# A change to a kernel

A Trainium2 kernel in raw Bass. Each change is traced through the code before it is run; then its result is given, and at the end why.

## The inputs

From the reference program:

~~~python
kernel_name = 'mk_metaformer_d4_conv_nchw256_r4_406051'
~~~

The reference program's inputs, by name, type and shape:

~~~text
x: float32 [8, 64, 16, 16]
L0_conv_Wq: float32 [64, 64]
L0_conv_bq: float32 [64]
L0_conv_Wk: float32 [64, 64]
L0_conv_bk: float32 [64]
L0_conv_Wv: float32 [128, 64]
L0_conv_bv: float32 [128]
L0_conv_Wf: float32 [64, 64]
L0_conv_bf: float32 [64]
L0_conv_bn_gamma: float32 [64]
L0_conv_bn_beta: float32 [64]
L0_conv_bn_mean: float32 [64]
L0_conv_bn_var: float32 [64]
L0_ffn_router_w: float32 [8, 64]
L0_ffn_w1: float32 [8, 64, 64]
L0_ffn_b1: float32 [8, 64]
L0_ffn_w2: float32 [8, 64, 64]
L0_ffn_b2: float32 [8, 64]
L1_conv_qkv_w: float32 [192, 64]
L1_conv_qkv_b: float32 [192]
L1_conv_fc_w: float32 [4, 4]
L1_conv_fc_b: float32 [4]
L1_conv_ln_g: float32 [16]
L1_conv_ln_b: float32 [16]
L1_conv_proj_w: float32 [64, 64]
L1_conv_proj_b: float32 [64]
L1_ffn_gate_w: float32 [64, 16]
L1_ffn_gate_b: float32 [16]
L1_ffn_w1: float32 [16, 64, 128]
L1_ffn_w2: float32 [16, 64, 128]
L1_ffn_w3: float32 [16, 128, 64]
L2_conv_phi_w: float32 [24, 256]
L2_conv_phi_b: float32 [24]
L2_conv_rms_w: float32 [256]
L2_conv_alpha_pre: float32 [1]
L2_conv_alpha_post: float32 [1]
L2_conv_alpha_res: float32 [1]
L2_conv_conv_w: float32 [64, 64, 3, 3]
L2_conv_conv_b: float32 [64]
L2_ffn_router_w: float32 [8, 64]
L2_ffn_w1: float32 [8, 64, 64]
L2_ffn_b1: float32 [8, 64]
L2_ffn_w2: float32 [8, 64, 64]
L2_ffn_b2: float32 [8, 64]
L3_conv_codebook: float32 [256, 64]
L3_ffn_gate_w: float32 [64, 8]
L3_ffn_gate_b: float32 [8]
L3_ffn_W1: float32 [8, 64, 128]
L3_ffn_b1: float32 [8, 128]
L3_ffn_W2: float32 [8, 128, 64]
L3_ffn_b2: float32 [8, 64]
~~~

## The kernel

This version passes the check below. Parts that the changes do not touch are left out, as marked.

~~~python
import concourse.bass as bass
from concourse import mybir
from contextlib import ExitStack
B, C, H, W = 8, 64, 16, 16
P = 128
NT = B * H * W // P
HALF = NT // 2
NPIX = H * W
DILS = (1, 2, 4, 8)
PADX = 8
CODES = 256
EPS_C, EPS_T = 1e-6, 1e-5
MOE = [dict(E=8, D2=64, act="gelu", skip=True, norm=True, swiglu=False),
       dict(E=16, D2=128, act="silu", skip=False, norm=True, swiglu=True),
       dict(E=8, D2=64, act="gelu", skip=True, norm=True, swiglu=False),
       dict(E=8, D2=128, act="gelu", skip=False, norm=False, swiglu=False)]
PACKS = {
    "x": [("xT", P, NT * C)],
    "c0": [("wqkv", P, 256), ("bqkv", P, 256), ("ident", P, P), ("headmask", P, 128),
           ("headmean", P, P), ("blockmask", P, 16), ("wf", P, 64), ("bf", P, 64), ("bng", P, 64), ("bnb", P, 64),
           ("bnm", P, 64), ("bnv", P, 64)],
    "c1": [("xR", P, NT * C)],
# ... lines 23 to 34 left out
STAGED = ("m0", "m1", "m2", "m3")
WSCALE = 64.0
CSCALE = 16.0
SPREAD = [0, 2]
DIRECT = [1, 3]
SPLIT = [("c0", "wqkv"), ("r", "rw0"), ("m0", "w1_0"), ("m0", "w2_0"), ("l1", "qkvw"), ("r", "rw1"), ("m1", "w1_1"),
         ("m1", "wu_1"), ("m1", "w2_1"), ("l2", "convw"), ("r", "rw2"), ("m2", "w1_2"), ("m2", "w2_2"), ("l2", "cbT"),
         ("r", "rw3"), ("m3", "w1_3"), ("m3", "w2_3")]
SPLIT_COLS = 512
PACK_OF = {name: pk for pk, name in SPLIT}
HIGHS = ["wqkv", "w1_1", "wu_1", "w2_1", "rw0", "w1_0", "w2_0", "qkvw", "rw1", "rw2", "w1_2", "w2_2", "rw3", "w1_3",
         "convw", "cbT", "w2_3"]
POOL_LOWS = ["wqkv", "w1_1", "wu_1", "convw", "cbT", "w2_3"]
VEC_LOWS = [name for name in HIGHS if name not in POOL_LOWS]
HALF_PACK = [("identh", P, P), ("rowshift", P, 3 * P), ("sel0", 16, 4 * P), ("sel3", 16, 8 * P)]
def pack_columns(spec):
    at, where = 0, {}
    for name, rows, cols in spec:
        where[name] = (at, rows, cols)
        at += cols
    return where, at
def metaformer(nc: bass.Bass, dram, codebook, out):
    fp32, fp16, i32, u32 = mybir.dt.float32, mybir.dt.float16, mybir.dt.int32, mybir.dt.uint32
    ALU = mybir.AluOpType
    ACT = mybir.ActivationFunctionType
    AX = mybir.AxisListType.X
    ctx = ExitStack()
    with ctx:
        def sb(name, shape, dt=fp32):
            return ctx.enter_context(nc.sbuf_tensor(name, shape, dt))
        def sem(name):
            return ctx.enter_context(nc.semaphore(name))
        packs, K = {}, {}
        kvx_mem = sb("kvx_mem", [P, 3 * (NT + 2 * PADX) * 2 * C])
        staged_at = NT * 256
        for pk, spec in PACKS.items():
            where, width = pack_columns(spec)
            if pk in STAGED:
                packs[pk] = kvx_mem[:, staged_at:staged_at + width]
                staged_at += width
            else:
                packs[pk] = sb("pack_" + pk, [P, width])[:, :]
            for name, (at, rows, cols) in where.items():
# ... lines 78 to 82 left out
        WH, WL = {}, {}
        for _, name in SPLIT + [("", "mix"), ("", "projs")]:
            cols = K[name].shape[1] if name in K else 64
            WH[name] = sb(name + "_high", [P, cols], fp16)[:, :]
            WL[name] = sb(name + "_low", [P, cols], fp16)[:, :]
# ... lines 88 to 160 left out
        DEPTH = 8
        HIGH_LAG, LOW_LAG, LAG, PLAIN_LAG = 2, 3, 5, 3
        ring = DEPTH * 512
        g = kvx_mem[:, 0:ring].rearrange("p (a c) -> p a c", a=DEPTH)
        gw = kvx_mem[:, ring:2 * ring].rearrange("p (a c) -> p a c", a=DEPTH)
        gh = kvx_mem[:, 2 * ring:5 * ring // 2].bitcast(fp16).rearrange("p (a c) -> p a c", a=DEPTH)
        gl = kvx_mem[:, 5 * ring // 2:3 * ring].bitcast(fp16).rearrange("p (a c) -> p a c", a=DEPTH)
        b2low = sb("b2low", [16, 65])
        b2both = sb("b2both", [16, 64], fp16)
        bank = [ctx.enter_context(nc.psum_tensor(f"bank{i}", [P, 512], fp32)) for i in range(8)]
        loaded = {pk: sem("loaded_" + pk) for pk in packs}
        S = {n: sem(n) for n in (
            "vec_step src_ready high_ready low_ready halves_T chan_act chan_vec weight_scaled weight_high weight_low_pool weight_low_vec "
            "consts_set qkv_out qkv_in sq_ready qk_normed q_T q_chan kv_out kv_sq "
            "norm_begun kvn_out heads_ready gate_out gmax_ready gexp_ready gated wf_in wf_out "
            "logits_out sub_ready exp_ready comb_ready comb_T comb_act comb_vec b2_ready "
            "h_out act_out cb_out weighted out_added routed b2_both base_ready unit_high unit_low_vec unit_low_pool second_out acc_in "
            "logit_product logit_summed value_product tap_row_summed kv1_out kv1_in shift_out shift_in att_sub att_exp mix_set mix_out pb_out pbias_in "
            "cent_ready fsq_ready proj_out "
            "pads_set stack_T stack_act xsum_ready pool_out phis_ready poolT_in co_out cz_ready "
            "ce_ready post_ready bias_added conv_out conv_scaled conv_added cb_sq norm_out norm_set z_squared zz_ready dot_out nd_ready max_ready idx_ready gathered0 gathered1 gathered2 gathered3 stored").split()}
        block = ctx.enter_context(nc.Block())
        chunks = 4
        SPL = ["ln0", "ln1", "ln2", "stk", "fln", "ln3", "ln4", "ln5", "ln6", "ln7"]
        TRN = [x for x in SPL if x != "ln4"]
        units = [m["E"] * m["D2"] // P for m in MOE]
        first_unit = [chunks * sum(units[:m]) for m in range(4)]
        def spreads(m):
            return chunks * sum(units[a] for a in SPREAD if a < m)
        def added_before(m):
            return chunks * sum(units[a] for a in DIRECT if a < m)
        def low_on_pool(m, k):
            return MOE[m]["swiglu"] or k % 2 == 1
        def lows(m, k, pool):
            before = sum(low_on_pool(a, b) == pool for a in range(m) for b in range(chunks * units[a]))
            return before + sum(low_on_pool(m, b) == pool for b in range(k + 1))
        AFTER_MOE = ("ln2", "ln4", "ln6")
        LOGIT_ORDER = [(r, i) for r in (1, 0, 2) for i in range(4)]
        SUMMED_BY_TENSOR = 0
        SHIFTS = [(i, r) for r in (0, 2) for i in range(4)]
        slots = [big[:, 768 * n:768 * n + 768] for n in range(6)] + \
                [pool_prod[:, 768 * n:768 * n + 768] for n in range(3)]
        logit_slots = [slots[4 + n % 4] for n in range(4)] + slots[0:4] + [slots[4 + n % 4] for n in range(4)]
        def taps(r, i, a, c0, c1):
            first = kvx[:, r, PADX - DILS[i]:PADX - DILS[i] + NT, a, c0:c1]
            (part, parts), (tile, tiles), (one, cols) = first.ap
            return bass.AP(first.tensor, first.offset,
                           [[part, parts], [DILS[i] * tile, 3], [tile, tiles], [one, cols]])
        @block.sync
        def _(sp):
            for pk in ("x", "r", "m1", "l2", "m3"):
                sp.dma_start(packs[pk], dram[pk]).then_inc(loaded[pk], 16)
            for c in range(chunks):
                sp.wait_ge(S["out_added"], added_before(3) + units[3] * (c + 1))
                t = slice(4 * c, 4 * c + 4)
                sp.dma_start(out[:, t, :], res[:, t, :]).then_inc(S["stored"], 16)
            sp.wait_ge(S["stored"], 16 * chunks)
        @block.gpsimd
        def _(pool):
            def scale_weights(names):
                for name in names:
                    pool.wait_ge(loaded[PACK_OF[name]], 16)
                    nc.gpsimd.tensor_scalar(K[name], K[name], WSCALE, 1.0, ALU.mult, ALU.mult)\
                        .then_inc(S["weight_scaled"], 1)
            def weight_lows(names):
                for name in names:
                    pool.wait_ge(S["weight_high"], HIGHS.index(name) + 1)
                    cols = K[name].shape[1]
                    for at in range(0, cols, SPLIT_COLS):
                        part = slice(at, min(at + SPLIT_COLS, cols))
                        last = nc.gpsimd.tensor_tensor(WL[name][:, part], K[name][:, part], WH[name][:, part],
                                                       ALU.subtract)
                    last.then_inc(S["weight_low_pool"], 1)
            nc.gpsimd.memset(zrow[:, :], 0.0).then_inc(S["consts_set"], 1)
            nc.gpsimd.memset(probe[:, :], 0.0).then_inc(S["consts_set"], 1)
            nc.gpsimd.memset(minus[:, :], -WSCALE / 2).then_inc(S["consts_set"], 1)
            scale_weights(["wqkv"])
            weight_lows(["wqkv"])
            scale_weights(["w1_1", "wu_1"])
            weight_lows(["w1_1", "wu_1"])
            scale_weights(["convw", "cbT", "w2_3"])
            pool.wait_ge(S["gexp_ready"], 4)
            weight_lows(["convw", "cbT", "w2_3"])
            def with_skip(m):
                pool.wait_ge(S["src_ready"], chunks * (SPL.index(f"ln{2 * m + 1}") + 1))
                nc.gpsimd.tensor_tensor(base[:, :, :], res[:, :, :], xn[:, :, :], ALU.add).then_inc(S["base_ready"], 1)
            def unit_lows(m):
                for k in range(chunks * units[m]):
                    if low_on_pool(m, k):
                        n = first_unit[m] + k
                        pool.wait_ge(S["unit_high"], n + 1)
                        nc.gpsimd.tensor_tensor(gl[:, n % DEPTH, :], gw[:, n % DEPTH, :], gh[:, n % DEPTH, :],
                                                ALU.subtract).then_inc(S["unit_low_pool"], 1)
            def plain_lows():
                pool.wait_ge(S["routed"], 1)
                for k in range(chunks * units[3]):
                    if low_on_pool(3, k):
                        n = first_unit[3] + k
                        pool.wait_ge(S["unit_high"], n + 1)
                        nc.gpsimd.tensor_tensor(gl[:, n % DEPTH, :], g[:, n % DEPTH, :], gh[:, n % DEPTH, :],
                                                ALU.subtract).then_inc(S["unit_low_pool"], 1)
            with_skip(0)
            unit_lows(0)
            pool.wait_ge(S["second_out"], chunks * units[0])
            for x in (0, PADX + NT):
                nc.gpsimd.memset(kvx[:, :, x:x + PADX, :, :].rearrange("p r x a c -> p r (x a c)"), 0.0)\
                    .then_inc(S["pads_set"], 1)
            unit_lows(1)
            nc.gpsimd.tensor_tensor(cb2, K["cbT"], K["cbT"], ALU.mult).then_inc(S["cb_sq"], 1)
            pool.wait_ge(S["post_ready"], 1)
            nc.gpsimd.tensor_tensor(base[:, :, :], res[:, :, :],
                                    cbs[:, :].unsqueeze(1).broadcast_to([P, NT, C]), ALU.add)\
                .then_inc(S["bias_added"], 1)
            pool.wait_ge(S["bias_added"], 1)
            pool.wait_ge(S["conv_scaled"], 2)
            nc.gpsimd.tensor_tensor(base[:, :, :], base[:, :, :], fx[:, :, :], ALU.add).then_inc(S["conv_added"], 1)
            with_skip(2)
            unit_lows(2)
            for x in range(NT):
                pool.wait_ge(S["idx_ready"], x + 1)
                nc.gpsimd.indirect_dma_start(
                    out=zq[:, x, :], out_offset=None, in_=codebook,
                    in_offset=bass.IndirectOffsetOnAxis(ap=ix8[:, x, 0:1], axis=0))\
                    .then_inc(S[f"gathered{x // 4}"], 16)
            plain_lows()
        @block.scalar
        def _(act):
            for pk in ("c0", "half", "c1", "m0", "l1", "m2"):
                act.dma_start(packs[pk], dram[pk]).then_inc(loaded[pk], 16)
            def high(name, c, src=xn):
                act.wait_ge(S["src_ready"], chunks * SPL.index(name) + c + 1)
                nc.scalar.activation(xt[:, 4 * c:4 * c + 4, 0, :], src[:, 4 * c:4 * c + 4, :], ACT.Copy)\
                    .then_inc(S["high_ready"], 1)
            def split(name, between=None):
                src = {"stk": stk, "fln": fx}.get(name, xn)
                for c in range(2 if name in AFTER_MOE else 0, chunks):
                    high(name, c, src)
                if between:
                    between()
                if name in TRN:
                    act.wait_ge(S["halves_T"], 2 * TRN.index(name) + 1)
                    nc.scalar.activation(xs[:, 0:1024], bank[6][:, :].bitcast(fp16), ACT.Copy)\
                        .then_inc(S["chan_act"], 1)
            def load_table(function):
                act.wait_ge(S["consts_set"], 2)
                nc.scalar.activation(probe[:, 1:2], probe[:, 0:1], function)
            def moe(m):
                cfg = MOE[m]
                E = cfg["E"]
                for h in range(2):
                    act.wait_ge(S["sub_ready"], 2 * m + h + 1)
                    t = slice(HALF * h, HALF * h + HALF)
                    nc.scalar.activation(rp[:, t, 0:E], rl[:, t, 0:E], ACT.Exp).then_inc(S["exp_ready"], 1)
                load_table(ACT.Silu if cfg["swiglu"] else ACT.Gelu)
                if m in SPREAD:
                    act.wait_ge(S["comb_T"], 2 * SPREAD.index(m) + 1)
                    nc.scalar.activation(cT[0:2 * E, 0:1024], bank[4][0:2 * E, :].bitcast(fp16), ACT.Copy)\
                        .then_inc(S["comb_act"], 1)
                N = chunks * units[m]
                if m == 3:
                    for k in range(N):
                        n = first_unit[m] + k
                        act.wait_ge(S["h_out"], n + 1)
                        if n >= DEPTH:
                            act.wait_ge(S["second_out"], n - DEPTH + 1)
                        for dst, done in ((g, "act_out"), (gh, "unit_high")):
                            nc.scalar.activation(dst[:, n % DEPTH, :], bank[k % 4][:, :], ACT.Gelu,
                                                 bias=K["b1_3"][:, k % units[m]:k % units[m] + 1],
                                                 scale=1 / WSCALE).then_inc(S[done], 1)
                    return
                for k in range(N + LAG + 1):
                    n = first_unit[m] + k
                    if k == N + 3:
                        high(f"ln{2 * m + 2}", 0)
                        high(f"ln{2 * m + 2}", 1)
                    if k < N:
                        act.wait_ge(S["h_out"], n + 1)
                        if n >= DEPTH:
                            act.wait_ge(S["second_out"], n - DEPTH + 1)
                        if cfg["swiglu"]:
                            nc.scalar.activation(g[:, n % DEPTH, :], bank[k % 2][:, :], ACT.Silu, scale=1 / WSCALE)\
                                .then_inc(S["act_out"], 1)
                        else:
                            nc.scalar.activation(g[:, n % DEPTH, :], bank[k % 4][:, :], ACT.Gelu,
                                                 bias=K[f"b1_{m}"][:, k % units[m]:k % units[m] + 1],
                                                 scale=1 / WSCALE).then_inc(S["act_out"], 1)
                    if HIGH_LAG <= k < N + HIGH_LAG:
                        n -= HIGH_LAG
                        act.wait_ge(S["weighted"], n + 1)
                        nc.scalar.activation(gh[:, n % DEPTH, :], gw[:, n % DEPTH, :], ACT.Copy)\
                            .then_inc(S["unit_high"], 1)
            def weight_high(name):
                if name in POOL_LOWS:
                    act.wait_ge(S["weight_scaled"], POOL_LOWS.index(name) + 1)
                else:
                    act.wait_ge(loaded[PACK_OF[name]], 16)
                nc.scalar.activation(WH[name], K[name], ACT.Copy, scale=1.0 if name in POOL_LOWS else WSCALE)\
                    .then_inc(S["weight_high"], 1)
            def square(n):
                act.wait_ge(S["qkv_in"], n + 1)
                nc.scalar.activation(big[:, 256 * n:256 * n + 256].rearrange("p (t c) -> p t c", c=P),
                                     qkv[:, 2 * n:2 * n + 2, 0:P], ACT.Square).then_inc(S["sq_ready"], 1)
# ... lines 363 to 423 left out
            def squares(h):
                nc.scalar.activation(fq[:, 8 * h:8 * h + 8, :], xn[:, 8 * h:8 * h + 8, :], ACT.Square)\
                    .then_inc(S["z_squared"], 1)
# ... lines 427 to 438 left out
        def _(dve):
            V = nc.vector
            steps = [0]
            def seq(ins):
                steps[0] += 1
                ins.then_inc(S["vec_step"], 1)
                dve.wait_ge(S["vec_step"], steps[0])
            def bc(ap, n):
                return ap.unsqueeze(len(ap.shape)).broadcast_to(list(ap.shape) + [n])
            def row(ap, n):
                return ap.unsqueeze(1).broadcast_to([ap.shape[0], n] + list(ap.shape[1:]))
            def rsqrt(dst, src, n):
                bits = seed[:, 0:n]
                seq(V.tensor_scalar(bits, src.bitcast(i32), 1, None, ALU.arith_shift_right))
                seq(V.tensor_scalar(dst.bitcast(i32), bits, -1.0, float(0x5F1FFFF9), ALU.mult, ALU.add))
                tmp, part = bits.bitcast(fp32), step_part[:, 0:n]
                seq(V.scalar_tensor_tensor(tmp, dst, -0.703952253, dst, ALU.mult, ALU.mult))
                seq(V.tensor_tensor(tmp, tmp, src, ALU.mult))
                seq(V.scalar_tensor_tensor(dst, tmp, 1.68191391, dst, ALU.add, ALU.mult))
                V.scalar_tensor_tensor(tmp, dst, -1.0, dst, ALU.mult, ALU.mult)
                seq(V.tensor_scalar_mul(part, dst, 3.0 / 8))
                seq(V.tensor_tensor(tmp, tmp, src, ALU.mult))
                seq(V.scalar_tensor_tensor(tmp, tmp, 10.0 / 3, tmp, ALU.add, ALU.mult))
                seq(V.scalar_tensor_tensor(dst, tmp, 5.0, part, ALU.add, ALU.mult))
            def low(name, c, src=xn):
                t = slice(4 * c, 4 * c + 4)
                dve.wait_ge(S["high_ready"], chunks * SPL.index(name) + c + 1)
                V.tensor_tensor(xt[:, t, 1, :], src[:, t, :], xt[:, t, 0, :], ALU.subtract)\
                    .then_inc(S["low_ready"], 1)
            def split(name):
                src = {"stk": stk, "fln": fx}.get(name, xn)
                for c in range(2 if name in AFTER_MOE else 0, chunks):
                    low(name, c, src)
                if name in TRN:
                    dve.wait_ge(S["halves_T"], 2 * TRN.index(name) + 2)
                    V.tensor_copy(xs[:, 1024:2048], bank[7][:, :].bitcast(fp16)).then_inc(S["chan_vec"], 1)
            def stats(src, x0, x1, eps, signal=False):
                for x in range(x0, x1):
                    last = V.bn_stats(bst[:, x, :], src[:, x, :])
                    if x == x0 and signal:
                        last.then_inc(S["norm_begun"], 1)
                seq(last)
# ... lines 481 to 488 left out
            def normed(src, x0, x1):
                seq(V.tensor_tensor(xn[:, x0:x1, :], src[:, x0:x1, :], bc(mean[:, x0:x1], C), ALU.subtract))
                for x in range(x0, x1, 4):
                    V.tensor_tensor(xn[:, x:x + 4, :], xn[:, x:x + 4, :], bc(rstd[:, x:x + 4], C), ALU.mult)\
                        .then_inc(S["src_ready"], 1)
            def code_distance(h):
                t = slice(8 * h, 8 * h + 8)
                dve.wait_ge(S["z_squared"], h + 1)
                seq(V.tensor_reduce(zz[:, t], fq[:, t, :], AX, ALU.add))
                V.tensor_scalar_mul(zz[:, t], zz[:, t], -1.0).then_inc(S["zz_ready"], 1)
            def ln(s, src, eps):
                x0 = 8 if f"ln{s}" in AFTER_MOE else 0
                stats(src, x0, NT, eps, signal=True)
                rsqrt(rstd[:, x0:NT], veps[:, x0:NT], NT - x0)
                normed(src, x0, NT)
                dve.wait_ge(S["src_ready"], chunks * SPL.index(f"ln{s}") + chunks)
                if s == 6:
                    code_distance(0)
                split(f"ln{s}")
            def alternate(ins):
                steps[0] += 1
                ins.then_inc(S["vec_step"], 1)
                dve.wait_ge(S["vec_step"], steps[0] - 1)
            def routing(m):
                cfg = MOE[m]
                E = cfg["E"]
                rank = row(K["rank8" if E == 8 else "rank16"], HALF)
                halves = (slice(0, HALF), slice(HALF, NT))
                A = [[a[:, t, 0:E] for a in (rl, rp, rk, o1, o2)] for t in halves]
                D = [[a[:, t] for a in rm] for t in halves]
                dve.wait_ge(S["logits_out"], m + 1)
                logits = bank[5][:, 0:NT * E].rearrange("p (t e) -> p t e", e=E)
                for (L, _, _, _, _), t in zip(A, halves):
                    if f"gb{m}" in K:
                        alternate(V.scalar_tensor_tensor(L, logits[:, t, :], 1 / WSCALE, row(K[f"gb{m}"], HALF),
                                                         ALU.mult, ALU.add))
                    else:
                        alternate(V.tensor_scalar_mul(L, logits[:, t, :], 1 / WSCALE))
                for (L, _, _, _, _), d in zip(A, D):
# ... lines 528 to 558 left out
                if cfg["norm"]:
                    for (_, Ex, _, _, _), d in zip(A, D):
                        alternate(V.tensor_reduce(d[5], Ex, AX, ALU.add))
                    if m != 1:
                        for d in D:
                            alternate(V.scalar_tensor_tensor(d[1], d[1], 1e-12, d[5], ALU.mult, ALU.max))
                total = 5 if m == 1 else 1
                for d in D:
                    alternate(V.reciprocal(d[2], d[total]))
                if m in DIRECT:
                    out_scale = 1 / (WSCALE * CSCALE) if cfg["swiglu"] else 1 / WSCALE
                    for (_, Ex, _, _, _), d in zip(A, D):
                        last = V.scalar_tensor_tensor(Ex, Ex, out_scale, bc(d[2], E), ALU.mult, ALU.mult)
                        if m == 3 and d is D[1]:
                            last.then_inc(S["routed"], 1)
                            dve.wait_ge(S["routed"], 1)
                        else:
                            alternate(last)
                    dve.wait_ge(S["vec_step"], steps[0])
                    return
                for (_, Ex, _, _, _), d in zip(A, D):
                    alternate(V.tensor_tensor(Ex, Ex, bc(d[2], E), ALU.mult))
# ... lines 581 to 592 left out
            def moe(m):
                cfg = MOE[m]
                routing(m)
                U = units[m]
                N = chunks * U
                if cfg["swiglu"]:
                    gated_units(m)
                    return
                if m == 3:
                    plain_units(m)
                    return
                for k in range(N + LAG + 1):
                    n = first_unit[m] + k
                    if k < N:
                        dve.wait_ge(S["act_out"], n + 1)
                        src = g[:, n % DEPTH, :]
                        dve.wait_ge(S["cb_out"], spreads(m) + k + 1)
                        V.tensor_tensor(gw[:, n % DEPTH, :], src, bank[4 + k % 2][:, :], ALU.mult)\
                            .then_inc(S["weighted"], 1)
                    if LOW_LAG <= k < N + LOW_LAG and not low_on_pool(m, k - LOW_LAG):
                        n -= LOW_LAG
                        dve.wait_ge(S["unit_high"], n + 1)
                        V.tensor_tensor(gl[:, n % DEPTH, :], gw[:, n % DEPTH, :], gh[:, n % DEPTH, :],
                                        ALU.subtract).then_inc(S["unit_low_vec"], 1)
                    if k == N and m < 3:
                        rsqrt(rstd[:, 0:8], veps[:, 0:8], 8)
                        normed(res, 0, 8)
                    if k == N + LAG and m < 3:
                        low(f"ln{2 * m + 2}", 0)
                        low(f"ln{2 * m + 2}", 1)
                    if k == LAG + 2 * U + 1 and m < 3:
                        dve.wait_ge(S["acc_in"], SPREAD.index(m) * chunks + 2)
                        stats(res, 0, 8, EPS_C)
                    if k > LAG and (k - LAG) % U == 0:
                        c = (k - LAG) // U - 1
                        dve.wait_ge(S["second_out"], first_unit[m] + U * (c + 1))
                        src = base if cfg["skip"] else res
                        if cfg["skip"]:
                            dve.wait_ge(S["base_ready"], m // 2 + 1)
# ... lines 632 to 636 left out
            def add_output(m, j):
                U = units[m]
                c, e = j // U, j % U
                dve.wait_ge(S["second_out"], first_unit[m] + j + 1)
                if j >= 1:
                    dve.wait_ge(S["out_added"], added_before(m) + j)
                for t in range(4):
                    x = 4 * c + t
                    last = V.scalar_tensor_tensor(res[:, x, :], bank[4 + j % 4][:, 64 * t:64 * t + 64],
                                                  rp[:, x, e:e + 1], res[:, x, :], ALU.mult, ALU.add)
                last.then_inc(S["out_added"], 1)
            def gated_units(m):
                U, N, n0 = units[m], chunks * units[m], first_unit[m]
                for k in range(N + LAG + 1):
                    if k < N:
                        dve.wait_ge(S["act_out"], n0 + k + 1)
                        V.scalar_tensor_tensor(gw[:, (n0 + k) % DEPTH, :], g[:, (n0 + k) % DEPTH, :], CSCALE / WSCALE,
                                               bank[2 + k % 2][:, :], ALU.mult, ALU.mult).then_inc(S["weighted"], 1)
                    j = k - LAG
                    if 0 <= j < N:
                        add_output(m, j)
                    if k == LAG + 2 * U + 1:
                        dve.wait_ge(S["out_added"], added_before(m) + 2 * U + 2)
                        stats(res, 0, 8, EPS_C)
                    if k == N:
                        rsqrt(rstd[:, 0:8], veps[:, 0:8], 8)
                        normed(res, 0, 8)
                    if k == N + LAG:
                        low(f"ln{2 * m + 2}", 0)
                        low(f"ln{2 * m + 2}", 1)
                dve.wait_ge(S["out_added"], added_before(m) + N)
            def plain_units(m):
                N, n0 = chunks * units[m], first_unit[m]
                for k in range(N + PLAIN_LAG):
                    if k < N and not low_on_pool(m, k):
                        n = n0 + k
                        dve.wait_ge(S["unit_high"], n + 1)
                        V.tensor_tensor(gl[:, n % DEPTH, :], g[:, n % DEPTH, :], gh[:, n % DEPTH, :],
                                        ALU.subtract).then_inc(S["unit_low_vec"], 1)
                    if k >= PLAIN_LAG:
                        add_output(m, k - PLAIN_LAG)
            dve.wait_ge(loaded["x"], 16)
            ln(0, K["xT"].rearrange("p (t c) -> p t c", c=C), EPS_C)
            def weight_lows(names):
                for name in names:
                    dve.wait_ge(S["weight_high"], HIGHS.index(name) + 1)
                    V.scalar_tensor_tensor(WL[name], K[name], WSCALE, WH[name], ALU.mult, ALU.subtract)\
                        .then_inc(S["weight_low_vec"], 1)
            dve.wait_ge(loaded["c0"], 16)
            for n in range(8):
                dve.wait_ge(S["qkv_out"], n + 1)
                V.scalar_tensor_tensor(qkv[:, 2 * n:2 * n + 2, :],
                                       bank[n % 4][:, :].rearrange("p (t c) -> p t c", c=256), 1 / WSCALE,
                                       row(K["bqkv"], 2), ALU.mult, ALU.add).then_inc(S["qkv_in"], 1)
                if n in (4, 6, 7):
                    n0, n1 = {4: (0, 3), 6: (3, 6), 7: (6, 8)}[n]
                    dve.wait_ge(S["sq_ready"], n1)
                    last = V.tensor_reduce(veps[:, 4 * n0:4 * n1],
                                           big[:, 256 * n0:256 * n1].rearrange("p (t c) -> p t c", c=64), AX, ALU.add)
            seq(last)
            seq(V.tensor_scalar(veps[:, 0:32], veps[:, 0:32], 1.0 / 64, 1e-8, ALU.mult, ALU.add))
            rsqrt(ms[:, :], veps[:, 0:32], 32)
            qk = qkv[:, :, 0:P].rearrange("p t (a c) -> p t a c", a=2)
            rq = ms[:, :].rearrange("p (t a) -> p t a", a=2)
            for a, dst in ((1, qk[:, :, 1, :]), (0, q1[:, :, :])):
                for t in (slice(0, HALF), slice(HALF, NT)):
                    V.tensor_tensor(dst[:, t, :], qk[:, t, a, :], bc(rq[:, t, a], 64), ALU.mult)\
                        .then_inc(S["qk_normed"], 1)
            seq(V.tensor_scalar_add(small[:, :], K["bnv"], 1e-5))
# ... lines 706 to 794 left out
            for n, (r, i) in enumerate(LOGIT_ORDER):
# ... lines 796 to 801 left out
                if r == SUMMED_BY_TENSOR:
                    last.then_inc(S["logit_product"], 1)
                else:
                    seq(last)
                    seq(V.tensor_reduce(bank[r][:, 96 * i:96 * i + 96], product.rearrange("p (g c) -> p g c", c=8), AX,
# ... lines 807 to 823 left out
            def outputs_in(i):
                dve.wait_ge(S["tap_row_summed"], 3 * i + 3)
                V.tensor_tensor(s3[:, i, :, :, :],
                                bank[2 + i][:, 0:256].rearrange("p (x h c) -> p x h c", h=2, c=8),
                                bc(total[:, i, :, :], 8), ALU.mult)
            for i in range(4):
                for r in range(3):
                    if i == 0:
                        dve.wait_ge(S["att_exp"], r + 1)
                    m = 3 * i + r
                    product = slots[m % 6] if i < 3 else slots[6 + r]
                    if 6 <= m < 9:
                        dve.wait_ge(S["tap_row_summed"], m - 5)
# ... lines 837 to 845 left out
                if i == 0:
                    seq(V.tensor_reduce(ls[:, :].rearrange("p (i g) -> p i g", i=4),
                                        le[:, :, :, :].rearrange("p i t g -> p i g t"), AX, ALU.add))
                    seq(V.reciprocal(ls[:, :], ls[:, :]))
                else:
                    outputs_in(i - 1)
            seq(V.tensor_reduce(stk[:, :, 48:64], pool_prod[:, :].rearrange("p (t x c) -> p x c t", t=9, c=16), AX,
# ... lines 853 to 911 left out
            M = hx[:, 8:24].rearrange("p (a b) -> p a b", b=4)
            MT = hx[:, 8:24].rearrange("p (a b) -> p b a", b=4)
            for step in range(40):
                v = M if step % 2 == 0 else MT
                total = V.tensor_reduce(rs4[:, :], v, AX, ALU.add)
                if step == 0:
# ... lines 918 to 960 left out
        def _(pe):
            T = nc.tensor
            ident = K["ident"]
            def transposed(name):
                for j in range(2):
                    if name in AFTER_MOE:
                        pe.wait_ge(S["acc_in"], chunks * SPREAD.index(AFTER_MOE.index(name)) + 3 + j)
                    for x in range(8):
                        if x % 4 == 0:
                            pe.wait_ge(S["low_ready"], chunks * SPL.index(name) + 2 * j + x // 4 + 1)
                        mm = T.transpose(bank[6 + j][:, :].bitcast(fp16)[:, P * x:P * x + P],
                                         xt[:, 8 * j + x, :, :].rearrange("p a c -> p (a c)"), K["identh"])
                    mm.then_inc(S["halves_T"], 1)
            def chan_ready(name):
                pe.wait_ge(S["chan_act"], TRN.index(name) + 1)
                pe.wait_ge(S["chan_vec"], TRN.index(name) + 1)
            def project(dst, x, name):
                T.matmul(dst, xs[:, P * x:P * x + P], WH[name], start=True, stop=False)
                return T.matmul(dst, xs[:, P * x:P * x + P], WL[name], start=False, stop=True)
            def keep_warm(n, unused=7):
                for _ in range(n):
                    T.matmul(bank[unused][:, :], xs[:, 0:P], xs[:, 0:512], start=True, stop=True)
            def warm_for_norm(s, n):
                pe.wait_ge(S["norm_begun"], s + 1)
                keep_warm(n, unused=2)
            def split_weights(name):
                if name in POOL_LOWS:
                    pe.wait_ge(S["weight_low_pool"], POOL_LOWS.index(name) + 1)
                else:
                    pe.wait_ge(S["weight_low_vec"], VEC_LOWS.index(name) + 1)
            def moe(m):
                cfg = MOE[m]
                E, U = cfg["E"], units[m]
                sel = K["sel3" if m == 3 else "sel0"]
                N = chunks * U
                n0 = first_unit[m]
                ahead = 0 if cfg["swiglu"] else 1
                early_units = 2 if cfg["swiglu"] else 4
                def first(k):
                    n, c, un = n0 + k, k // U, k % U
                    hb = 2 if cfg["swiglu"] else 4
                    if k >= hb:
                        pe.wait_ge(S["unit_high" if m == 3 else "act_out"], n - hb + 1)
                    if cfg["swiglu"] and k >= 2:
                        pe.wait_ge(S["weighted"], n - 1)
                    x = xs[:, 512 * c:512 * c + 512]
                    names = [(f"w1_{m}", bank[k % hb])] + ([("wu_1", bank[2 + k % 2])] if cfg["swiglu"] else [])
                    for name, dst in names:
                        T.matmul(dst[:, :], WH[name][:, P * un:P * un + P], x, start=True, stop=False)
                        mm = T.matmul(dst[:, :], WL[name][:, P * un:P * un + P], x, start=False, stop=True)
                    mm.then_inc(S["h_out"], 1)
                def spread(k):
                    n, c, un = n0 + k, k // U, k % U
                    if k >= 2:
                        pe.wait_ge(S["weighted"], n - 1)
                    T.matmul(bank[4 + k % 2][:, :], sel[:, P * un:P * un + P], cT[0:2 * E, 512 * c:512 * c + 512],
                             start=True, stop=True).then_inc(S["cb_out"], 1)
                def second(k):
                    n, c, un = n0 + k, k // U, k % U
                    out_bank = bank[4 + k % 4 if m in DIRECT else 6 + c % 2]
                    if m in DIRECT and k >= 4:
                        pe.wait_ge(S["out_added"], added_before(m) + k - 3)
                    if m == 3:
                        T.matmul(out_bank[:, 0:256], sel[:, P * un:P * un + P],
                                 b2both[:, :].unsqueeze(1).broadcast_to([16, 4, 64]),
                                 start=True, stop=False, skip_group_check=True)
                    if un == 0 and m in SPREAD:
                        if SPREAD.index(m) * chunks + c >= 2:
                            pe.wait_ge(S["acc_in"], SPREAD.index(m) * chunks + c - 1)
                        for t in range(4):
                            for b in range(2):
                                T.matmul(out_bank[:, 64 * t:64 * t + 64],
                                         cT[0:2 * E, 512 * c + P * t:512 * c + P * t + P], b2s[:, b, :],
                                         start=(t == 0 and b == 0), stop=False, skip_group_check=True)
                    pe.wait_ge(S["unit_high"], n + 1)
                    for part, a in ((gh, 0), (gl, 1)):
                        if a == 1:
                            on_pool = low_on_pool(m, k)
                            pe.wait_ge(S["unit_low_pool" if on_pool else "unit_low_vec"], lows(m, k, on_pool))
                        for t in range(4):
                            for b, w in ((0, WH), (1, WL)):
                                mm = T.matmul(out_bank[:, 64 * t:64 * t + 64],
                                              part[:, n % DEPTH, P * t:P * t + P],
                                              w[f"w2_{m}"][:, 64 * un:64 * un + 64],
                                              start=(cfg["swiglu"] and t == 0 and a == 0 and b == 0),
                                              stop=(a == 1 and (m in DIRECT or un == U - 1)),
                                              skip_group_check=True)
                    mm.then_inc(S["second_out"], 1)
                chan_ready(f"ln{2 * m + 1}")
                split_weights(f"w2_{m}")
                for x in range(NT):
                    mm = project(bank[5][:, E * x:E * x + E], x, f"rw{m}")
                mm.then_inc(S["logits_out"], 1)
                for k in range(early_units):
                    first(k)
                keep_warm(12)
                if m in SPREAD:
                    for j in range(2):
                        pe.wait_ge(S["comb_ready"], 2 * SPREAD.index(m) + j + 1)
                        for x in range(8):
                            mm = T.transpose(bank[4 + j][0:2 * E, :].bitcast(fp16)[:, P * x:P * x + P],
                                             c2[:, 8 * j + x, 0:2 * E], K["identh"])
                        mm.then_inc(S["comb_T"], 1)
                    keep_warm(6)
# ... lines 1065 to 1067 left out
                if m == 3:
                    pe.wait_ge(S["b2_both"], 1)
                    for k in range(N + PLAIN_LAG - 1):
                        if early_units <= k + ahead < N:
                            first(k + ahead)
                        if k >= PLAIN_LAG - 1:
                            second(k - PLAIN_LAG + 1)
                    return
                for k in range(N + LAG):
                    if early_units <= k + ahead < N:
                        first(k + ahead)
                    if k < N and m in SPREAD:
                        spread(k)
                    if k >= LAG:
# ... lines 1082 to 1095 left out
            for j in range(4):
                if j % 2 == 0:
                    pe.wait_ge(S["qk_normed"], j // 2 + 1)
                for e in range(2):
                    for h in range(2):
                        tt = 2 * (2 * j + e) + h
                        mm = T.matmul(bank[4][64 * h:64 * h + 64, P * j:P * j + P], qkv[:, tt, 64:128],
                                      qkv[:, tt, 128:256], start=(j == 0 and e == 0), stop=(j == 3 and e == 1),
                                      skip_group_check=True)
            mm.then_inc(S["kv_out"], 1)
# ... lines 1106 to 1165 left out
            for m in range(9):
                pe.wait_ge(S["value_product"], m + 1)
                for s in range(3):
                    mm = T.matmul(bank[2 + m // 3][:, 0:256], ident, slots[m % 6][:, 256 * s:256 * s + 256],
                                  start=(m % 3 == 0 and s == 0), stop=(m % 3 == 2 and s == 2))
                mm.then_inc(S["tap_row_summed"], 1)
            for name, weight, done in (("stk", "mix", "mix_out"), ("fln", "projs", "proj_out")):
                if name == "stk":
                    keep_warm(8, unused=5)
                else:
                    pe.wait_ge(S["fsq_ready"], 1)
                    keep_warm(12, unused=2)
                transposed(name)
                chan_ready(name)
                for x in range(NT):
                    mm = project(bank[x // 8][:, 64 * (x % 8):64 * (x % 8) + 64], x, weight)
                mm.then_inc(S[done], 1)
            warm_for_norm(3, 20)
            transposed("ln3")
# ... lines 1185 to 1208 left out
            for h in range(2):
                T.matmul(bank[h][:, :], zrow[:, 0:P], zrow[:, :], start=True, stop=False, skip_group_check=True)
            for x in range(NT):
                pe.wait_ge(S["stack_act"], x + 1)
                for x0, x1 in ((max(x - 1, 0), min(x + 2, 8)), (max(x - 1, 8), min(x + 2, NT))):
                    if x0 >= x1:
                        continue
                    dst = bank[x0 // 8][:, 64 * (x0 % 8):64 * (x0 % 8) + 64 * (x1 - x0)]
                    for r in range(3):
                        for w in (WH, WL):
                            taps = w["convw"][:, 192 * r + 64 * (x0 - x + 1):192 * r + 64 * (x1 - x + 1)]
                            mm = T.matmul(dst, stack[:, r, x, :], taps, start=False, stop=(x == NT - 1),
                                          skip_group_check=True)
                if x in (8, NT - 1):
# ... lines 1223 to 1231 left out
            for n in range(8):
                if n >= 4:
                    pe.wait_ge(S["nd_ready"], 2 * (n - 3))
                for x in (2 * n, 2 * n + 1):
                    dst = bank[n % 4][:, 256 * (x % 2):256 * (x % 2) + 256]
                    for a in range(2):
                        T.matmul(dst, minus[:, :], code_norm[:, a, :], start=(a == 0), stop=False)
                    for w in (WH, WL):
                        mm = T.matmul(dst, xs[:, P * x:P * x + P], w["cbT"], start=False, stop=(w is WL))
                mm.then_inc(S["dot_out"], 1)
            warm_for_norm(7, 16)
            transposed("ln7")
            moe(3)
def kernel(**inputs):
# ... lines 1246 to 1288 left out
    parts["lng"] = np.tile(v["L1_conv_ln_g"], 8)[:, None]
    parts["lnb"] = np.broadcast_to(np.tile(v["L1_conv_ln_b"], 8)[:, None], (P, P))
# ... lines 1291 to 1305 left out
    for name, E, per, size in (("sel0", 8, 2, 1.0), ("sel3", 8, 1, 1.0)):
        expert = np.arange(E // per * P) // (P // per)
        parts[name] = (np.tile(np.arange(E), 2)[:, None] == expert[None, :]) * size
    def pack(spec, dtype):
        where, width = pack_columns(spec)
        a = np.zeros((P, width), dtype)
        for name, (at, rows, cols) in where.items():
            a[0:rows, at:at + cols] = parts[name].astype(dtype) if dtype != np.float32 else parts[name]
        return a
    nc = bacc.Bacc("TRN2", target_bir_lowering=False, num_devices=1)
    arrays, dram = {}, {}
    for pk, spec in PACKS.items():
# ... lines 1318 to 1320 left out
    for name, a in arrays.items():
        dram[name[3:]] = nc.dram_tensor(name, a.shape, mybir.dt.from_np(a.dtype), kind="ExternalInput").ap()
    codebook = dram.pop("codebook")
    out = nc.dram_tensor("out_tokens", (P, NT, C), mybir.dt.float32, kind="ExternalOutput").ap()
    metaformer(nc, dram, codebook, out)
    r = run_bass_kernel_spmd(nc, [arrays], core_ids=[0])
    tokens = r.results[0]["out_tokens"]
    return tokens.reshape(B, H, W, C).transpose(0, 3, 1, 2)
~~~

## The check

Each version is built for the chip and then run in the instruction-level simulator with its race detector on. The run must end, and the outputs must be finite and agree with the reference within bounds. A version can fail by a data race, a semaphore race, a deadlock, NaN or inf, wrong values, a read of memory that it has not written, or a refusal by the build. The simulator fills memory that was never written with NaN and refuses most reads of bytes that still belong to an earlier tile.

## Change 1, to the kernel above

~~~diff
--- before.py
+++ after.py
@@ -194,6 +194,11 @@
         def lows(m, k, pool):
             before = sum(low_on_pool(a, b) == pool for a in range(m) for b in range(chunks * units[a]))
             return before + sum(low_on_pool(m, b) == pool for b in range(k + 1))
+        def high_on_vector(k):
+            return k % 4 == 2
+        def highs_by_scalar(k):
+            return highs_before_last + sum(not high_on_vector(a) for a in range(k + 1))
+        highs_before_last = first_unit[3]
         AFTER_MOE = ("ln2", "ln4", "ln6")
         LOGIT_ORDER = [(r, i) for r in (1, 0, 2) for i in range(4)]
         SUMMED_BY_TENSOR = 0
@@ -256,7 +261,7 @@
                 for k in range(chunks * units[3]):
                     if low_on_pool(3, k):
                         n = first_unit[3] + k
-                        pool.wait_ge(S["unit_high"], n + 1)
+                        pool.wait_ge(S["unit_high"], highs_by_scalar(k))
                         nc.gpsimd.tensor_tensor(gl[:, n % DEPTH, :], g[:, n % DEPTH, :], gh[:, n % DEPTH, :],
                                                 ALU.subtract).then_inc(S["unit_low_pool"], 1)
             with_skip(0)
@@ -323,7 +328,7 @@
                         act.wait_ge(S["h_out"], n + 1)
                         if n >= DEPTH:
                             act.wait_ge(S["second_out"], n - DEPTH + 1)
-                        for dst, done in ((g, "act_out"), (gh, "unit_high")):
+                        for dst, done in ((g, "act_out"), (gh, "unit_high"))[:1 if high_on_vector(k) else 2]:
                             nc.scalar.activation(dst[:, n % DEPTH, :], bank[k % 4][:, :], ACT.Gelu,
                                                  bias=K["b1_3"][:, k % units[m]:k % units[m] + 1],
                                                  scale=1 / WSCALE).then_inc(S[done], 1)
@@ -670,7 +675,11 @@
                 for k in range(N + PLAIN_LAG):
                     if k < N and not low_on_pool(m, k):
                         n = n0 + k
-                        dve.wait_ge(S["unit_high"], n + 1)
+                        if high_on_vector(k):
+                            dve.wait_ge(S["act_out"], n + 1)
+                            seq(V.tensor_copy(gh[:, n % DEPTH, :], g[:, n % DEPTH, :]))
+                        else:
+                            dve.wait_ge(S["unit_high"], highs_by_scalar(k))
                         V.tensor_tensor(gl[:, n % DEPTH, :], g[:, n % DEPTH, :], gh[:, n % DEPTH, :],
                                         ALU.subtract).then_inc(S["unit_low_vec"], 1)
                     if k >= PLAIN_LAG:
@@ -1000,7 +1009,11 @@
                     n, c, un = n0 + k, k // U, k % U
                     hb = 2 if cfg["swiglu"] else 4
                     if k >= hb:
-                        pe.wait_ge(S["unit_high" if m == 3 else "act_out"], n - hb + 1)
+                        if m == 3:
+                            pe.wait_ge(S["act_out"], n - hb + 1)
+                            pe.wait_ge(S["unit_high"], highs_by_scalar(k - hb))
+                        else:
+                            pe.wait_ge(S["act_out"], n - hb + 1)
                     if cfg["swiglu"] and k >= 2:
                         pe.wait_ge(S["weighted"], n - 1)
                     x = xs[:, 512 * c:512 * c + 512]
@@ -1032,7 +1045,10 @@
                                 T.matmul(out_bank[:, 64 * t:64 * t + 64],
                                          cT[0:2 * E, 512 * c + P * t:512 * c + P * t + P], b2s[:, b, :],
                                          start=(t == 0 and b == 0), stop=False, skip_group_check=True)
-                    pe.wait_ge(S["unit_high"], n + 1)
+                    if m == 3 and high_on_vector(k):
+                        pe.wait_ge(S["unit_low_vec"], lows(m, k, False))
+                    else:
+                        pe.wait_ge(S["unit_high"], highs_by_scalar(k) if m == 3 else n + 1)
                     for part, a in ((gh, 0), (gl, 1)):
                         if a == 1:
                             on_pool = low_on_pool(m, k)
~~~

### Trace

1. The diff, hunk by hunk.
- Hunk 1 adds `high_on_vector(k)`, `highs_by_scalar(k)` and `highs_before_last = first_unit[3]`.
- Hunk 2 (Pool, `plain_lows`) changes the `unit_high` wait value.
- Hunk 3 (scalar, m == 3) drops the `gh` activation and its `unit_high` increment for k % 4 == 2.
- Hunk 4 (vector, `plain_units`): for those k it waits on `act_out`, copies `g` to `gh` under `seq`, then subtracts. Other even k wait on `highs_by_scalar(k)`.
- Hunk 5 (tensor, `first`): for m == 3 it waits on both `act_out` and `unit_high` before rewriting bank k % 4.
- Hunk 6 (tensor, `second`): vector-made highs are awaited through `unit_low_vec`, the others through `highs_by_scalar(k)`.

2. Constants. `units` is [4, 16, 4, 8], `chunks` is 4, so `first_unit` is [0, 16, 80, 96] and N for m = 3 is 32. Does `unit_high` stand at 96 when m = 3 begins? In the scalar `moe`, `HIGH_LAG <= k < N + HIGH_LAG` gives one increment per unit for m = 0, 1, 2: 16 + 64 + 16 = 96. The base is right.

3. Counts inside m = 3. The scalar raises `unit_high` at k = 0, 1, 3, 4, 5, 7 and so on. `highs_by_scalar` gives 97 at k = 0, 98 at 1, 98 at 2, 99 at 3, 100 at 4. At k = 17 the skipped units are 2, 6, 10, 14, so 96 + 18 - 4 = 110. At k = 31 it gives 96 + 24 = 120, which equals the total of increments. No wait asks for more than is produced, and each non-skipped k waits for its own increment.

4. Python form. `[...][:1 if high_on_vector(k) else 2]` parses as a slice whose upper bound is the conditional, so the skipped units keep only `(g, "act_out")`. `highs_before_last` is bound before any engine body runs, and `first_unit` is already defined. `steps` and `seq` are in the vector body's scope.

5. Which engine makes the low for a skipped k? `low_on_pool(3, k)` is `k % 2 == 1` without swiglu. k = 2, 6, ..., 30 are even, so all eight reach the new vector branch. No skipped high goes unwritten, and Pool never needs a vector-made high. Pool at k = 1 waits for 98, which is unit 1's own high; that activation follows the `g` activation on ScalarE's strict FIFO, so `g` is ready too.

6. Copy to subtract on the vector engine. The Trainium skill (VectorE page) warns that the DRAIN does not make a same-engine read-after-write safe. Is the copy fenced? `seq(V.tensor_copy(gh..., g...))` increments `vec_step` and waits for `steps[0]`, so the subtract starts after completion. `routing(3)` uses `alternate`, which bumps the same counter, and the `routed` instruction bypasses both counter and increment together. The final `dve.wait_ge(S["vec_step"], steps[0])` leaves the count exact. All printed increments of `vec_step` come from the vector engine with matching steps. Part of routing is left out and is not guessed at.

7. Can the new vector write to `gh` meet an old reader or writer? k = 2 gives n = 98, slot 2, previously n = 90. The scalar writes `g` only after `second_out` ≥ 91. Tensor's `second` for n = 90 had waited for that unit's `unit_high` and low, and its increment hangs on the last matmul, with matmuls completing in order. So the scalar's old `gh` write, the vector's old subtract and the tensor reads all precede `act_out` = 99, which is what the vector awaits with `n + 1`. Middle trip: k = 18, n = 114, slot 2, previous user n = 106, wait `second_out` ≥ 107, then `act_out` ≥ 115. Last: k = 30, n = 126, slot 6, `second_out` ≥ 119, `act_out` ≥ 127. `gl` of the slot is covered by the same chain. The dropped `unit_high` wait guarded nothing else here.

8. Next reuse of those slots. At k = 10 the scalar rewrites `g` slot 2 after `second_out` ≥ 99. `second(2)` waits for `unit_low_vec`, raised by the subtract, which follows the copy. Both vector reads of `g` are therefore over.

9. Tensor reads of `gh` for a skipped k. `lows(3, 2, False)` counts vector lows through k = 2. Vector lows before m = 3 are 8 + 0 + 8 = 16, so k = 0 makes 17 and k = 2 makes 18. The subtract of unit 2 is the 18th increment of `unit_low_vec`, and it starts only after the fenced copy. Thus both `gh` and `gl` stand when the first `gh` matmul of `second(2)` goes. At k = 30 the value is 16 + 16 = 32, the last increment.

10. PSUM banks in `first`. Does bank k % 4 lose a reader's guard? first(6), n = 102, reuses bank 2 of unit 2: `act_out` ≥ 99 covers the only remaining read, and `highs_by_scalar(2)` = 98 is harmless. first(7) reuses bank 3: `act_out` ≥ 100 and `unit_high` ≥ 99, both activations of unit 3. first(31) waits `act_out` ≥ 124 and `highs_by_scalar(27)` = 96 + 28 - 7 = 117, unit 27's own increment. The vector copy reads SBUF `g`, not the bank, so no new bank party appears.

11. Could a cycle arise? Vector at trip j + 3 needs `act_out` of unit j + 3, hence first(j + 3), which tensor issues in trip j + 2 before second(j). first(j + 3) waits only for unit j - 1 on the scalar. second(j) needs low j, already done by vector, and for j ≥ 4 the add of unit j - 4, done in vector trip j - 1. Scalar unit n waits `second_out` n - 7: unit j + 3 needs second(j - 5), which needs nothing later than low j - 5 and add j - 9. Numeric case k = 10: the scalar needs second(2), which needs vector low 2, which needs act 2. The order is well founded; the tail has tensor's k up to 33 with second(31), and vector's k up to 34 with add 31.

12. Operands. The copy is [P, 512] fp32 to fp16, both in SBUF at partition 0, a legal VectorE form. `gh` and `g` are disjoint ranges of `kvx_mem` (columns 8192 to 10239 and 0 to 4095). Values: `gh` becomes fp16 of the fp32 Gelu and `gl` the remainder, so `gh + gl` still represents `g` as before. No space is added.

13. Weighing. No fault follows from the printed lines. The riskiest access is the vector's write to `gh[:, n % DEPTH, :]` in a slot tensor read eight units earlier; it is closed by `act.wait_ge(S["second_out"], n - DEPTH + 1)` ahead of `act_out`, and for the reader by `pe.wait_ge(S["unit_low_vec"], lows(m, k, False))`. The forecast is that the version passes.

Verdict before the run: it passes the check (chance of passing: 94 in 100).

### Result

The version passed the check. It also gave the right result on a Trainium2 chip.

## Why change 1 passed

A near version failed with a data race:

~~~text
RaceCondition: Single-core race (core 0)
READ(kvx_mem) without proper synchronization with prior op WRITE(kvx_mem) which is DVE instruction #1371, but this READ is only synchronized with DVE instructions through #1370.
Prior Instruction I-3716 : DVE TensorCopy wait:S[act_out]>=99 out=[dt.float16@kvx_mem_set+17408:[[24576, 128], [1, 512]]] in=[dt.float32@kvx_mem_set+1024:[[12288, 128], [1, 512]]]  update:S[vec_step]++1
[cut]
~~~

From that version to this one:

~~~diff
--- before.py
+++ after.py
@@ -1046,5 +1046,8 @@
                                          cT[0:2 * E, 512 * c + P * t:512 * c + P * t + P], b2s[:, b, :],
                                          start=(t == 0 and b == 0), stop=False, skip_group_check=True)
-                    pe.wait_ge(S["unit_high"], highs_by_scalar(k) if m == 3 else n + 1)
+                    if m == 3 and high_on_vector(k):
+                        pe.wait_ge(S["unit_low_vec"], lows(m, k, False))
+                    else:
+                        pe.wait_ge(S["unit_high"], highs_by_scalar(k) if m == 3 else n + 1)
                     for part, a in ((gh, 0), (gl, 1)):
                         if a == 1:
~~~

The weak place is `second(k)` for the units whose `gh` the vector engine now writes, k = 2, 6, ..., 30. Scalar raises no `unit_high` for them, so that semaphore cannot announce the data. In the near version tensor waits for `highs_by_scalar(k)`. At k = 2 this is 98, already met by the scalar's high of unit 1, while `gh` slot 2 may still be unwritten.

The message fits: its writer is `DVE TensorCopy wait:S[act_out]>=99`, with output `kvx_mem_set+17408`. That is fp16 element 16384 + 2 × 512, slot 2 of `gh`, for n = 98. The reader had DVE order only through #1370, one short of the copy #1371. The reader is not named; likely it is the first `gh` matmul of `second(2)`.

Here `pe.wait_ge(S["unit_low_vec"], lows(m, k, False))` asks for 18 at k = 2. Only the subtract of unit 2 supplies the 18th increment, and `seq(V.tensor_copy(...))` makes that subtract wait for the copy. The rule, that a wait meant to cover a write must name a count which can be reached only after that write, comes from the code and the message. The need for `seq` between the two vector instructions comes from the VectorE skill page.

The trace in hindsight. The forecast was right, and step 9 decided it: 16 earlier vector lows, 18 at k = 2 and 32 at k = 30 all recount. Step 13 names the same `unit_low_vec` wait, the one whose absence raced.

One step has false words. Step 11 says "second(j) needs low j, already done by vector". That holds for even j only; for odd j `low_on_pool` sends the low to Pool, which waits for the scalar's own high of that unit, so no cycle follows.

Step 6 left open the omitted part of routing; the pass shows that the printed sequence, with that part, keeps `vec_step` consistent in the simulator. The chip run gave the right result, which does not prove every timing.

To carry over. When some units of a buffer move to another producing engine, check for each consumer that its wait value for those units can be reached only after the new producer's write; a running count of the old producer is met early by a neighbouring unit.
